# A change to a kernel

A Trainium2 kernel in raw Bass. Each change is traced through the code before it is run; then its result is given, and at the end why.

## The inputs

From the reference program:

~~~python
kernel_name = 'mk_conv_preact_d1_conv_nchw256_d2cb5a'
_drawn_inputs = setup_inputs
def setup_inputs(seed: int = 0):
    np.random.seed(seed)
    _w = jnp.asarray
    def _rec_inputs():
        import jax
        import jax.numpy as jnp
        _gk = jax.random.key(seed)
        x = -0.0003957 + 1 * jax.random.normal(jax.random.fold_in(_gk, 1), (16, 256, 56, 56), jnp.float32)
        return x
    x = _rec_inputs()
    def _L0_conv_setup():
        import jax, jax.numpy as jnp
        import numpy as np
        DIM, K, B, H, W = (256, 7, 16, 56, 56)
        EPS = 1e-05
        def _conv(x, w, pad, groups=1):
            return jax.lax.conv_general_dilated(x, w, window_strides=(1, 1), padding=[(pad, pad), (pad, pad)], dimension_numbers=('NCHW', 'OIHW', 'NCHW'), feature_group_count=groups)
        def _bn(x, g, b, m, v):
            scale = g / jnp.sqrt(v + EPS)
            bias = b - m * scale
            return x * scale[None, :, None, None] + bias[None, :, None, None]
        def _silu(x):
            return x * jax.nn.sigmoid(x)
        key = jax.random.key(seed)
        ks = jax.random.split(key, 12)
        f = lambda k_, shp, s=0.05: jax.random.normal(k_, shp, jnp.float32) * s
        d = {'x': jax.random.normal(ks[0], (B, DIM, H, W), jnp.float32), 'w3': f(ks[1], (DIM, DIM, 3, 3)), 'g1': 1.0 + f(ks[2], (DIM,)), 'b1': f(ks[3], (DIM,)), 'm1': f(ks[4], (DIM,)), 'v1': jax.random.uniform(ks[4], (DIM,), jnp.float32) + 0.5, 'w1': f(ks[5], (DIM, DIM, 1, 1)), 'g2': 1.0 + f(ks[6], (DIM,)), 'b2': f(ks[7], (DIM,)), 'm2': f(ks[8], (DIM,)), 'v2': jax.random.uniform(ks[8], (DIM,), jnp.float32) + 0.5, 'dw7': f(ks[9], (DIM, 1, 7, 7)), 'dwk': f(ks[10], (DIM, 1, K, K)), 'g3': 1.0 + f(ks[11], (DIM,)), 'b3': f(ks[11], (DIM,)), 'm3': f(ks[11], (DIM,)), 'v3': jax.random.uniform(ks[11], (DIM,), jnp.float32) + 0.5}
        return d
    _L0_conv_all = _L0_conv_setup()
    _L0_conv_in = {k: v for k, v in _L0_conv_all.items() if k in ('w3', 'g1', 'b1', 'm1', 'v1', 'w1', 'g2', 'b2', 'm2', 'v2', 'dw7', 'dwk', 'g3', 'b3', 'm3', 'v3', )}
    del _L0_conv_all
    return {
        "x": x,
        "L0_conv_w3": _L0_conv_in["w3"],
        "L0_conv_g1": _L0_conv_in["g1"],
        "L0_conv_b1": _L0_conv_in["b1"],
        "L0_conv_m1": _L0_conv_in["m1"],
        "L0_conv_v1": _L0_conv_in["v1"],
        "L0_conv_w1": _L0_conv_in["w1"],
        "L0_conv_g2": _L0_conv_in["g2"],
        "L0_conv_b2": _L0_conv_in["b2"],
        "L0_conv_m2": _L0_conv_in["m2"],
        "L0_conv_v2": _L0_conv_in["v2"],
        "L0_conv_dw7": _L0_conv_in["dw7"],
        "L0_conv_dwk": _L0_conv_in["dwk"],
        "L0_conv_g3": _L0_conv_in["g3"],
        "L0_conv_b3": _L0_conv_in["b3"],
        "L0_conv_m3": _L0_conv_in["m3"],
        "L0_conv_v3": _L0_conv_in["v3"],
    }
def setup_inputs(seed=0):
    import zlib
    import numpy as np
    out = dict(_drawn_inputs(seed))
    spreads = {}
    factors = {'L0_conv_b1': 3.752,
     'L0_conv_m1': 3.216,
     'L0_conv_g2': 3.666,
     'L0_conv_b2': 3.26,
     'L0_conv_m2': 3.269,
     'L0_conv_b3': 3.17,
     'L0_conv_m3': 3.018}
    for name, (base, spread) in spreads.items():
        noise = np.random.default_rng([zlib.crc32(name.encode()), seed]).standard_normal(out[name].shape)
        drawn = base * np.exp(spread * noise) if base else spread * noise
        out[name] = jnp.asarray(drawn.astype(out[name].dtype))
    for name, factor in factors.items():
        out[name] = (out[name] * factor).astype(out[name].dtype)
    return out
~~~

## The kernel

This version passes the check below. Parts that the changes do not touch are left out, as marked.

~~~python
from contextlib import ExitStack
import numpy as np
import concourse.bass as bass
from concourse import mybir
F32 = mybir.dt.float32
F16 = mybir.dt.float16
ALU = mybir.AluOpType
ACT = mybir.ActivationFunctionType
AXX = mybir.AxisListType.X
P = 128
B, C, H, W = 16, 256, 56, 56
HW = H * W
CT = C // P
GROUP_C = C // 32
GN_EPS = 1e-5
BN_EPS = 1e-5
XS = 32.0
WS = 256.0
K7 = 7
R7 = K7 // 2
STRIPS = 4
SW = W // STRIPS
PITCH = SW + 2 * R7
STRIP_PITCH = (H + R7) * PITCH
REACH = R7 * PITCH + R7
OUT_BLOCKS = -(-((STRIPS - 1) * STRIP_PITCH + PITCH * (H - 1) + SW) // P)
TAP_BLOCKS = 2
assert P + 2 * REACH <= TAP_BLOCKS * P
LEAD = REACH
IN_BLOCKS = OUT_BLOCKS + 1
STRIP = TAP_BLOCKS * P
VEC = STRIP + P
CC = 8
CHUNKS = C // CC
BH = B // 2
IN_BATCHES = -(-IN_BLOCKS // 4)
OUT_BATCHES = -(-OUT_BLOCKS // 4)
KW = 6
WPAD = W + 2
STEP_ROWS = H // 2
X_ROWS = STEP_ROWS + 1
QUADS = STEP_ROWS // 4
N3 = QUADS * W
NT = STEP_ROWS * W
LOW_SIZE = CT * KW * 3 * C + CT * X_ROWS * W
HIGH_SIZE = 4 * CT * NT + 3 * CT * KW * QUADS * WPAD + 2 * N3
def strip_centre():
    return LEAD + P - 1
def build(nc, x, w3, g1, b1, m1, v1, w1, g2, b2, m2, v2, dw7, dwk, g3, b3, m3, v3, ident_d, gmat_d, out):
    root = ExitStack()
    def sb(ctx, name, shape, dt=F32):
        return ctx.enter_context(nc.sbuf_tensor(name, shape, dt))
    def sem(name):
        return root.enter_context(nc.semaphore(name))
    x3 = x.rearrange("b c h w -> b c (h w)")
    out3 = out.rearrange("b c h w -> b c (h w)")
    vec_d = nc.dram_tensor("strip_vectors", [C, 2, VEC], F16, kind="Internal").ap()
    dw_d = nc.dram_tensor("depthwise_out", [B, C, HW], F32, kind="Internal").ap()
    st_d = nc.dram_tensor("gn_stats", [B, C, 2], F32, kind="Internal").ap()
    with root:
        pair = [root.enter_context(nc.psum_tensor(f"pair{i}", [P, 1024], F32)) for i in range(2)]
        bank = [root.enter_context(nc.psum_tensor(f"bank{i}", [P, 512], F32)) for i in (0, 1, 6, 7)]
        bank[2:2] = [pair[i][:, h * 512:(h + 1) * 512] for i in range(2) for h in range(2)]
        mem = Memory()
        mem.ident = sb(root, "ident", [P, P])
        mem.dw_scale = sb(root, "dw_scale", [P, CT])
        mem.scale1 = sb(root, "scale1", [P, CT])
        mem.bias1 = sb(root, "bias1", [P, CT])
        mem.fold3 = sb(root, "fold3", [P, CT])
        mem.bias3 = sb(root, "bias3", [P, CT])
        mem.stp = [sb(root, f"stp{h}", [P, CT, 2]) for h in range(2)]
        mem.mid = sb(root, "mid", [P, 2 * HW + IN_BLOCKS * P])
        mem.low = sb(root, "low", [P, LOW_SIZE])
        mem.high = sb(root, "high", [P, HIGH_SIZE])
        mem.wt, at = view(mem.low, 0, [CT, KW, 3, 2, C], F16)
        mem.X = [view(mem.low, at, [CT, X_ROWS, W])[0], view(mem.mid, 0, [CT, X_ROWS, W])[0]]
        mem.first_loaded = [sem(f"first_image_loaded{h}") for h in range(2)]
        mem.o_stored = [sem(f"depthwise_stored{s}") for s in range(2)]
# ... lines 79 to 82 left out
class Memory:
    pass
def view(region, at, shape, dt=F32):
    n = int(np.prod(shape)) // (1 if dt == F32 else 2)
    flat = region[:, at:at + n]
    if dt != F32:
        flat = flat.bitcast(dt)
    names = "abcdef"[:len(shape)]
    if len(shape) > 1:
        flat = flat.rearrange(f"p ({' '.join(names)}) -> p {' '.join(names)}", **dict(zip(names, shape)))
    return flat, at + n
def half_image(x3, st_d, b, h):
    r = 0 if h == 0 else STEP_ROWS - 1
    rows = x3[bass.ds(b, 1), :, r * W:(r + X_ROWS) * W].rearrange("a (k p) q -> p k (a q)", p=P)
    return rows, st_d[bass.ds(b, 1)].rearrange("a (k p) v -> p k (a v)", p=P)
def wait(eng, sem, value):
    if not isinstance(value, int) or value > 0:
        eng.wait_ge(sem, value)
def depthwise(nc, sb, sem, bank, pair, mem, weights, ident_d, dw7, dwk, x3, vec_d, dw_d, st_d, gmat_d):
    T, BK = bank[0:2], bank[6:8]
    GS = T[0]
    w3, w1, bn1, bn2, bn3 = weights
    ident, dw_scale = mem.ident, mem.dw_scale
    with ExitStack() as ctx:
        gmat = sb(ctx, "gmat", [P, P])
        Xa = [mem.mid[:, s * HW:(s + 1) * HW] for s in range(2)]
        Xp = mem.mid[:, 2 * HW:2 * HW + IN_BLOCKS * P]
        wk, at = view(mem.mid, 0, [CT, KW, 3, C])
        ws, at = view(mem.mid, at, [3, C])
        wh, _ = view(mem.mid, at, [3, C])
        wn, at = view(mem.low, 0, [CT, C, 9])
        wc, at = view(mem.low, at, [CT, C])
        d_shape, s_shape = [2, 2 * CC, IN_BLOCKS * BH], [CC, 2, STRIP]
        d0, at = view(mem.low, at, d_shape, F16)
        s0, _ = view(mem.low, at, s_shape, F16)
        wt = mem.wt
        at, Oc = 0, []
# ... lines 120 to 122 left out
        d1, at = view(mem.high, at, d_shape, F16)
        s1, at = view(mem.high, at, s_shape, F16)
        D, S, Y = [d0, d1], [s0, s1], []
        O, at = view(mem.high, at, [OUT_BLOCKS * P])
# ... lines 127 to 130 left out
        dwa, at = view(mem.high, y_at, [CT, K7 * K7])
        dwb, at = view(mem.high, at, [CT, K7 * K7])
        vec, at = view(mem.high, at, [CT, VEC])
        vech, _ = view(mem.high, at, [CT, 2, VEC], F16)
        dmax, dmin, dinv = (sb(ctx, n, [P, CT]) for n in ("dmax", "dmin", "dinv"))
        pn = sb(ctx, "pn", [P, 3, 4, CT])
        sd, rs, rt, fold = (sb(ctx, n, [P, 3, CT]) for n in ("sd", "rs", "rt", "fold"))
        wmax, wmin, winv = (sb(ctx, n, [P, CT]) for n in ("wmax", "wmin", "winv"))
# ... lines 139 to 144 left out
        one = sb(ctx, "one", [P, 1])
# ... lines 146 to 148 left out
        w_loaded, bn_loaded = sem("w_loaded"), sem("bn_loaded")
        w_step, bn_sqrt = sem("weight_steps"), sem("bn_sqrt")
        wt_full = [sem(f"wt_full{i}") for i in range(2)]
# ... lines 152 to 154 left out
        xp_ready = sem("xp_ready")
        t_full = [sem(f"t_full{i}") for i in range(2)]
        t_high = [sem(f"t_high{i}") for i in range(2)]
        t_low = [sem(f"t_low{i}") for i in range(2)]
        s_loaded = [sem(f"s_loaded{s}") for s in range(2)]
        cv_full = [sem(f"cv_full{i}") for i in range(2)]
        cv_free = [sem(f"cv_free{i}") for i in range(2)]
        bk_full, bk_free, packed = sem("bk_full"), sem("bk_free"), sem("packed")
        o_stored = mem.o_stored
        st_stored = [sem(f"st_stored{s}") for s in range(2)]
        q_pieces, q_aggr, q_gmean = sem("bn_pieces"), sem("bn_aggr"), sem("group_mean")
        q_diff, q_dev, q_gvar = sem("mean_diff"), sem("deviation"), sem("group_var")
        q_var, q_newton = sem("group_var_scaled"), sem("rsqrt_steps")
        q_std, q_rstd = sem("group_std"), sem("group_rstd")
        def chunks(eng, step):
            for n in range(2):
                step(n, 0, n)
            with eng.Fori(1, CHUNKS // 2 - 2) as m:
                step(m * 2, m, 0)
                step(m * 2 + 1, m, 1)
            for n in range(CHUNKS - 4, CHUNKS):
                step(n, n // 2, n % 2)
        def has(n, last):
            return not isinstance(n, int) or n <= last
        def is_step(n, k):
            return isinstance(n, int) and n == k
        def blocks_of(k, count):
            return range(4 * k, min(4 * k + 4, count))
        SLOTS = 2 * CC
        OUT_AT = SLOTS - OUT_BATCHES
        PIECES = 7
        strip_at = [min(STRIPS - 1, (512 * k + 511) // STRIP_PITCH) for k in range(OUT_BATCHES)]
        strip_in = [min(STRIPS - 1, (512 * k + 511 - LEAD + R7) // STRIP_PITCH) for k in range(IN_BATCHES)]
        batch_of = [(s * STRIP_PITCH + (H - 1) * PITCH + SW - 1) // 512 for s in range(STRIPS)]
        BATCHES = [(co, ci, k) for co in range(CT) for k in range(KW) for ci in range(CT)]
        WT_AT = SLOTS - len(BATCHES) // 2
        BN_STEPS = 12
        SCALE_STEPS = BN_STEPS + 8 * CT
        WEIGHT_STEPS = SCALE_STEPS + 11 * CT
        FILTER_STEPS = 11
        block = ctx.enter_context(nc.Block())
        @block.gpsimd
        def _(pool):
            def load_x(n, m, s):
                wait(pool, xp_ready, (n - 1) * STRIPS)
                src = x3[:, bass.ds(n * CC, CC), :].rearrange("b c q -> c b q")
                pool.dma_start(Xa[s], src).then_inc(xa_loaded[s], 16)
            nc.gpsimd.memset(one[:], 1.0).then_inc(s_one, 1)
            ones = one[:].unsqueeze(2).to_broadcast([P, H, SW])
            pool.wait_ge(s_one, 1)
            def pack(n, m, s):
                for k in range(STRIPS):
                    if k == 0:
                        wait(pool, o_stored[s], m * 16)
                    pool.wait_ge(bk_free, n * OUT_BATCHES + batch_of[k] + 1)
                    at = k * STRIP_PITCH
                    src = O[:, at:at + H * PITCH].rearrange("p (y x) -> p y x", x=PITCH)[:, :, 0:SW]
                    dst = Oc[s].rearrange("p (y x) -> p y x", x=W)[:, :, k * SW:(k + 1) * SW]
                    nc.gpsimd.tensor_tensor(dst, src, ones, ALU.mult).then_inc(packed, 1)
            for s in range(2):
                pool.dma_start(Xa[s], x3[:, s * CC:(s + 1) * CC, :].rearrange("b c q -> c b q")
                               ).then_inc(xa_loaded[s], 16)
            nc.gpsimd.memset(Xp, 0.0).then_inc(s_zero, 1)
            for s in range(2):
                load_x(2 + s, 1, s)
            def step(n, m, s):
                if not is_step(n, 0):
                    pack(n - 1, m - 1 + s, 1 - s)
                if has(n, CHUNKS - 5):
                    load_x(n + 4, m + 2, s)
                if is_step(n, CHUNKS - 1):
                    pool.wait_ge(cv_full[1], (CHUNKS - 1) * CC // 2)
                    first_half(0)
            def first_half(h):
                for s in range(2):
                    pool.wait_ge(st_stored[s], 16 * CHUNKS // 2)
                rows, stats = half_image(x3, st_d, 0, h)
                pool.dma_start(mem.X[h].rearrange("p k y x -> p k (y x)"), rows
                               ).then_inc(mem.first_loaded[h], 16)
                pool.dma_start(mem.stp[h][:], stats).then_inc(mem.first_loaded[h], 16)
            chunks(pool, step)
            for i in range(2):
                pool.wait_ge(wt_full[i], len(BATCHES) // 2)
            first_half(1)
            pack(CHUNKS - 1, CHUNKS // 2 - 1, 1)
        @block.sync
        def _(sp):
            with nc.allow_non_contiguous_dma(reason="small"):
                sp.dma_start(dwa, dw7.rearrange("(k p) o y x -> p k (o y x)", p=P)).then_inc(s_dw, 16)
                sp.dma_start(dwb, dwk.rearrange("(k p) o y x -> p k (o y x)", p=P)).then_inc(s_dw, 16)
            sp.dma_start(gmat[:], gmat_d).then_inc(s_const, 16)
            sp.dma_start(ident[:], ident_d).then_inc(s_const, 16)
            sp.wait_ge(s_filter, FILTER_STEPS)
            for k in range(CT):
                sp.dma_start(vec_d[k * P:(k + 1) * P], vech[:, k]).then_inc(s_vec, 16)
            sp.wait_ge(s_vec, 16 * CT)
            def load_strips(n, s):
                v = vec_d[bass.ds(n * CC, CC)]
                src = bass.AP(v.tensor, v.offset, [[1, P], [VEC, CC * 2], [1, STRIP]])
                sp.dma_start(S[s].rearrange("p c z m -> p (c z) m"), src).then_inc(s_loaded[s], 16)
            def store_stats(n, s):
                sp.wait_ge(q_rstd, n + 1)
                dst = st_d[:, bass.ds(n * CC, CC), :].rearrange("b c v -> c b v")
                sp.dma_start(dst, st[s][:]).then_inc(st_stored[s], 16)
            def store_out(n, s):
                sp.wait_ge(packed, n * STRIPS + STRIPS)
                dst = dw_d[:, bass.ds(n * CC, CC), :].rearrange("b c q -> c b q")
                sp.dma_start(dst, Oc[s]).then_inc(o_stored[s], 16)
            for s in range(2):
                load_strips(s, s)
            with nc.allow_non_contiguous_dma(reason="one value per channel"):
                for i, bns in enumerate((bn1, bn2, bn3)):
                    for j, a in enumerate(bns):
                        sp.dma_start(pn[:, i, j, :], a.rearrange("(k p) -> p k", p=P)).then_inc(bn_loaded, 16)
            for s in range(2):
                store_stats(s, s)
            sp.dma_start(wn.rearrange("p k i t -> p k (i t)"),
                         w3.rearrange("(k p) i y x -> p k (i y x)", p=P)).then_inc(w_loaded, 16)
            sp.dma_start(wc, w1.rearrange("(k p) i y x -> p k (i y x)", p=P)).then_inc(w_loaded, 16)
            def step(n, m, s):
                if has(n, CHUNKS - 3):
                    store_stats(n + 2, s)
                    sp.wait_ge(cv_full[1], (n + 1) * (CC // 2))
                    load_strips(n + 2, s)
                if not is_step(n, 0):
                    store_out(n - 1, 1 - s)
            chunks(sp, step)
            store_out(CHUNKS - 1, 1)
            for s in range(2):
                sp.wait_ge(st_stored[s], 16 * CHUNKS // 2)
        @block.tensor
        def _(pe):
            def group_mean(n):
                wait(pe, t_low[0], n * (IN_BATCHES // 2))
                pe.wait_ge(q_aggr, n + 1)
                nc.tensor.matmul(GS[:, 0:1], gmat[:], mv[:, 0:1], start=True, stop=True).then_inc(q_gmean, 1)
            def group_var(n):
                pe.wait_ge(q_dev, n + 1)
                nc.tensor.matmul(GS[:, 1:2], gmat[:], dev[:, 1:2], start=True, stop=True).then_inc(q_gvar, 1)
            def transpose_in(n, k):
                if k == 0:
                    pe.wait_ge(q_var, n + 1)
                if k == 0 or strip_in[k] > strip_in[k - 1]:
                    pe.wait_ge(xp_ready, n * STRIPS + strip_in[k] + 1)
                wait(pe, t_low[k % 2], n * (IN_BATCHES // 2) + k // 2)
                for j, b in enumerate(blocks_of(k, IN_BLOCKS)):
                    last = nc.tensor.transpose(T[k % 2][:, j * P:(j + 1) * P], Xp[:, b * P:(b + 1) * P], ident[:])
                last.then_inc(t_full[k % 2], 1)
            def transpose_out(n, s, k):
                if k == 0:
                    for i in range(2):
                        pe.wait_ge(cv_free[i], (n + 1) * (CC // 2))
                wait(pe, bk_free, n * OUT_BATCHES + k - 1)
                for j, b in enumerate(blocks_of(k, OUT_BLOCKS)):
                    last = nc.tensor.transpose(BK[k % 2][:, j * P:(j + 1) * P], Y[s][:, b, :], ident[:])
                last.then_inc(bk_full, 1)
            def convolve(n, s, c, h):
                if c == 0 and h == 0:
                    for i in range(2):
                        pe.wait_ge(t_low[i], (n + 1) * (IN_BATCHES // 2))
                    pe.wait_ge(s_loaded[s], (n - s) * 8 + 16)
                if h == 0:
                    wait(pe, cv_free[c % 2], n * (CC // 2) + c // 2)
                acc = pair[c % 2][:, h * 512:h * 512 + OUT_BLOCKS * BH]
                for z, (hs, hd) in enumerate(((0, 0), (0, 1), (1, 0))):
# ... lines 320 to 324 left out
                if h == 1:
                    last.then_inc(cv_full[c % 2], 1)
            def weights_batch(n):
                co, ci, k = BATCHES[n]
                if n == 0:
                    pe.wait_ge(w_step, WEIGHT_STEPS)
                pe.wait_ge(t_low[n % 2], CHUNKS * (IN_BATCHES // 2))
                wait(pe, wt_low[n % 2], n // 2)
                for d in range(3):
                    last = nc.tensor.transpose(T[n % 2][:, d * P:(d + 1) * P],
                                               wk[:, co, k, d, ci * P:(ci + 1) * P], ident[:])
                last.then_inc(wt_full[n % 2], 1)
            pe.wait_ge(s_const, 32)
            group_mean(0)
# ... lines 339 to 362 left out
        def _(act):
            def take_high(n, s, k):
                nb = len(blocks_of(k, IN_BLOCKS))
                act.wait_ge(t_full[k % 2], n * (IN_BATCHES // 2) + k // 2 + 1)
                dst = D[s][:, 0, :, 4 * k * BH:(4 * k + nb) * BH].rearrange("p g (k b) -> p k g b", b=BH)
                src = T[k % 2][:, 0:nb * P].rearrange("p (k g b) -> p k g b", g=2 * CC, b=BH)
                nc.scalar.copy(dst, src).then_inc(t_high[k % 2], 1)
            def take_conv(n, s, c):
                act.wait_ge(cv_full[c % 2], n * (CC // 2) + c // 2 + 1)
                dst = Y[s][:, :, c * B:(c + 1) * B].rearrange("p k (h b) -> p h k b", b=BH)
                src = pair[c % 2][:].rearrange("p (h q) -> p h q", h=2)[:, :, 0:OUT_BLOCKS * BH]
                nc.scalar.copy(dst, src.rearrange("p h (k b) -> p h k b", b=BH)).then_inc(cv_free[c % 2], 1)
            def take_out(n, k):
                if k == 0 or strip_at[k] > strip_at[k - 1]:
                    wait(act, packed, n * STRIPS - STRIPS + strip_at[k] + 1)
                act.wait_ge(bk_full, n * OUT_BATCHES + k + 1)
                blocks = blocks_of(k, OUT_BLOCKS)
                dst = O[:, blocks[0] * P:(blocks[-1] + 1) * P].rearrange("p (k m) -> p k m", m=P)
                src = BK[k % 2][:, 0:len(blocks) * P].rearrange("p (k m) -> p k m", m=P)
                nc.scalar.copy(dst, src[:, :, ::-1]).then_inc(bk_free, 1)
            def group_std(n):
                act.wait_ge(q_var, n + 1)
                nc.scalar.activation(std[:], var[:], ACT.Sqrt).then_inc(q_std, 1)
            def weights_high(n):
                co, ci, k = BATCHES[n]
                act.wait_ge(wt_full[n % 2], n // 2 + 1)
                nc.scalar.copy(wt[:, ci, k, :, 0, co * P:(co + 1) * P],
                               T[n % 2][:, 0:3 * P].rearrange("p (d m) -> p d m", m=P)).then_inc(wt_high[n % 2], 1)
            group_std(0)
            for k in range(IN_BATCHES):
                take_high(0, 0, k)
            group_std(1)
            act.wait_ge(w_step, 1)
            nc.scalar.activation(sd[:], pn[:, :, 3, :], ACT.Sqrt).then_inc(bn_sqrt, 1)
            act.wait_ge(s_vec, 16 * CT)
            def step(n, m, s):
                for j in range(SLOTS):
                    if j % 2 == 1:
                        take_conv(n, s, j // 2)
                    if not is_step(n, 0) and j >= OUT_AT:
                        take_out(n - 1, j - OUT_AT)
                    if has(n, CHUNKS - 2) and j < IN_BATCHES:
                        take_high(n + 1, 1 - s, j)
                    if has(n, CHUNKS - 3) and j == 12:
                        group_std(n + 2)
                    if is_step(n, CHUNKS - 1) and j >= WT_AT:
                        for i in range(2):
                            weights_high(2 * (j - WT_AT) + i)
            chunks(act, step)
            for k in range(OUT_BATCHES):
                take_out(CHUNKS - 1, k)
        @block.vector
        def _(dve):
            def stat_piece(n, m, s, k):
                if k == 0:
                    dve.wait_ge(xa_loaded[s], m * 16 + 16)
                size = HW // PIECES
                nc.vector.bn_stats(bn[:, k, :], Xa[s][:, k * size:(k + 1) * size]).then_inc(q_pieces, 1)
            def stat_pieces_done(n):
                dve.wait_ge(q_pieces, (n + 1) * PIECES)
            def stat_aggregate(n):
                nc.vector.bn_aggr(mv[:], bn[:].rearrange("p k v -> p (k v)")).then_inc(q_aggr, 1)
            def stat_deviation(n, m, s):
                dve.wait_ge(q_gmean, n + 1)
                wait(dve, st_stored[s], m * 16)
                wait(dve, xp_ready, n * STRIPS)
                nc.vector.tensor_scalar(neg[:], GS[:, 0:1], -1.0, None, ALU.mult)
                nc.vector.tensor_tensor(dev[:, 0:1], mv[:, 0:1], GS[:, 0:1], ALU.subtract).then_inc(q_diff, 1)
                dve.wait_ge(q_diff, n + 1)
                nc.vector.scalar_tensor_tensor(dev[:, 1:2], dev[:, 0:1], dev[:, 0:1], mv[:, 1:2],
                                               ALU.mult, ALU.add).then_inc(q_dev, 1)
            def stat_variance(n):
                dve.wait_ge(q_gvar, n + 1)
                nc.vector.tensor_scalar(var[:], GS[:, 1:2], GN_EPS, 1.0 / (XS * XS),
                                        ALU.add, ALU.mult).then_inc(q_var, 1)
            def stat_scale(n, s):
                r, t, u = (newton[:, i:i + 1] for i in range(3))
                dve.wait_ge(q_std, n + 1)
                nc.vector.reciprocal(r, std[:]).then_inc(q_newton, 1)
                dve.wait_ge(q_newton, n * 4 + 1)
                nc.vector.scalar_tensor_tensor(t, r, r, var[:], ALU.mult, ALU.mult).then_inc(q_newton, 1)
# ... lines 444 to 449 left out
            def normalise(n, s, k):
                if k == 0 and not is_step(n, 0):
                    dve.wait_ge(t_full[(IN_BATCHES - 1) % 2], n * (IN_BATCHES // 2))
                lo, hi = max(0, k * SW - R7), min(W, (k + 1) * SW + R7)
                skip = lo - (k * SW - R7)
                at = LEAD - R7 + k * STRIP_PITCH
                dst = Xp[:, at:at + H * PITCH].rearrange("p (y x) -> p y x", x=PITCH)[:, :, skip:skip + hi - lo]
                src = Xa[s].rearrange("p (y x) -> p y x", x=W)[:, :, lo:hi]
                nc.vector.tensor_scalar(dst, src, neg[:], st[s][:, 1:2], ALU.add, ALU.mult).then_inc(xp_ready, 1)
            def take_low(n, s, k):
                nb = len(blocks_of(k, IN_BLOCKS))
                dve.wait_ge(t_high[k % 2], n * (IN_BATCHES // 2) + k // 2 + 1)
                high, low = (D[s][:, z, :, 4 * k * BH:(4 * k + nb) * BH].rearrange("p g (k b) -> p k g b", b=BH)
                             for z in range(2))
                src = T[k % 2][:, 0:nb * P].rearrange("p (k g b) -> p k g b", g=2 * CC, b=BH)
                nc.vector.tensor_tensor(low, src, high, ALU.subtract).then_inc(t_low[k % 2], 1)
            def prepare_filters():
                done = 0
                def link(ins, hold=True):
                    nonlocal done
                    ins.then_inc(s_filter, 1)
                    done += 1
                    if hold:
                        dve.wait_ge(s_filter, done)
                link(nc.vector.memset(vec, 0.0), False)
                dve.wait_ge(s_dw, 32)
# ... lines 476 to 493 left out
            def link(ins, hold=True):
                nonlocal done
                ins.then_inc(w_step, 1)
                done += 1
                if hold:
                    dve.wait_ge(w_step, done)
            def bn_variance():
                dve.wait_ge(bn_loaded, 16 * 12)
                link(ts(pn[:, :, 3, :], pn[:, :, 3, :], BN_EPS, None, ALU.add), False)
            def prepare_bn():
                var = pn[:, :, 3, :]
                dve.wait_ge(bn_sqrt, 1)
                link(v.reciprocal(rs[:], sd[:]))
                link(tt(rt[:], rs[:], rs[:], ALU.mult))
                link(tt(rt[:], rt[:], var, ALU.mult))
                link(ts(rt[:], rt[:], -0.5, 1.5, ALU.mult, ALU.add))
                link(tt(rs[:], rs[:], rt[:], ALU.mult))
                link(tt(fold[:], rs[:], pn[:, :, 0, :], ALU.mult))
                link(tt(pn[:, :, 2, :], pn[:, :, 2, :], fold[:], ALU.mult))
                link(tt(pn[:, :, 1, :], pn[:, :, 1, :], pn[:, :, 2, :], ALU.subtract))
                link(tt(mem.bias1[:], pn[:, 0, 1, :], pn[:, 1, 1, :], ALU.add), False)
                link(v.tensor_copy(mem.bias3[:], pn[:, 2, 1, :]), False)
                link(v.tensor_copy(mem.fold3[:], fold[:, 2, :]), False)
                assert done == BN_STEPS
            def scale_weights(k):
                if k == 0:
                    dve.wait_ge(w_loaded, 32)
                link(ts(wn[:, k], wn[:, k], fold[:, 0, k:k + 1], None, ALU.mult))
                link(stt(wn[:, k, :, 4], wc[:, k], fold[:, 1, k:k + 1], wn[:, k, :, 4], ALU.mult, ALU.add))
                flat = wn[:, k].rearrange("p i t -> p (i t)")
                one = slice(k, k + 1)
                link(v.tensor_reduce(wmax[:, one], flat, AXX, ALU.max), False)
                link(v.tensor_reduce(wmin[:, one], flat, AXX, ALU.min))
                link(stt(wmax[:, one], wmin[:, one], -1.0, wmax[:, one], ALU.mult, ALU.max))
                link(ts(wmax[:, one], wmax[:, one], 1e-30, None, ALU.max))
                link(ts(mem.scale1[:, one], wmax[:, one], 1.0 / (WS * XS), None, ALU.mult), False)
                link(v.reciprocal(winv[:, one], wmax[:, one]))
                assert done == BN_STEPS + 8 * (k + 1)
            def transform_weights(k):
                if k == 0:
                    dve.wait_ge(t_full[(IN_BATCHES - 1) % 2], CHUNKS * (IN_BATCHES // 2))
                one = slice(k, k + 1)
                taps = wn[:, k].rearrange("p i (y x) -> p y x i", x=3)
                link(ts(wk[:, k, 5], taps[:, 2], winv[:, one], WS, ALU.mult, ALU.mult), False)
                link(ts(wk[:, k, 0], taps[:, 0], winv[:, one], WS / 4, ALU.mult, ALU.mult), False)
                link(ts(wh, taps[:, 1], winv[:, one], WS / 6, ALU.mult, ALU.mult))
                link(ts(ws, wk[:, k, 5], -1.0 / 6, None, ALU.mult))
                link(stt(ws, wk[:, k, 0], -4.0 / 6, ws, ALU.mult, ALU.add))
                link(tt(wk[:, k, 1], ws, wh, ALU.subtract), False)
                link(tt(wk[:, k, 2], ws, wh, ALU.add))
                link(ts(ws, wk[:, k, 5], 1.0 / 6, None, ALU.mult))
                link(stt(ws, wk[:, k, 0], 1.0 / 6, ws, ALU.mult, ALU.add))
                link(stt(wk[:, k, 3], wh, 0.5, ws, ALU.mult, ALU.add), False)
                link(stt(wk[:, k, 4], wh, -0.5, ws, ALU.mult, ALU.add))
                assert done == SCALE_STEPS + 11 * (k + 1)
            def weights_low(n):
                co, ci, k = BATCHES[n]
                dve.wait_ge(wt_high[n % 2], n // 2 + 1)
                dst = wt[:, ci, k, :, :, co * P:(co + 1) * P]
                nc.vector.tensor_tensor(dst[:, :, 1], T[n % 2][:, 0:3 * P].rearrange("p (d m) -> p d m", m=P),
                                        dst[:, :, 0], ALU.subtract).then_inc(wt_low[n % 2], 1)
            prepare_filters()
            for k in range(PIECES):
# ... lines 557 to 578 left out
            def step(n, m, s):
# ... lines 580 to 593 left out
                            stat_scale(n + 2, s)
                            for k in range(STRIPS):
                                normalise(n + 2, s, k)
                    if is_step(n, CHUNKS - 1) and j >= WT_AT:
                        for i in range(2):
                            weights_low(2 * (j - WT_AT) + i)
                if is_step(n, 0):
                    prepare_bn()
                if is_step(n, CHUNKS - 4) or is_step(n, CHUNKS - 3):
                    scale_weights(n - CHUNKS + 4)
                if is_step(n, CHUNKS - 2):
                    for k in range(CT):
                        transform_weights(k)
            chunks(dve, step)
def dense(nc, sb, sem, bank, mem, x3, dw_d, st_d, out3):
    ctx = ExitStack()
    with ctx:
        wt, stp = mem.wt, mem.stp
        dw_scale, scale1, bias1, fold3, bias3 = mem.dw_scale, mem.scale1, mem.bias1, mem.fold3, mem.bias3
        X = mem.X
        at, xn, tmp, small = CT * X_ROWS * W, [], [], []
# ... lines 615 to 623 left out
        at, dwt, xr, y, rep, U, Uf = 0, [], [], [], [], [], []
# ... lines 625 to 650 left out
        ORDER = (1, 2, 3, 4, 0, 5)
        HALVES = 2
        PER = KW // HALVES
        T_STEPS = 6
        def slot_bank(g, i):
            return bank[(g * KW + i) % 8]
        def images(eng, image):
            image(0, True)
            with eng.Fori(1, B - 1) as b:
                image(b, True)
            image(B - 1, False)
        def previous(b, h, c):
            if c == 1:
                return b * 2 + h, h, b, 0
            if isinstance(b, int) and b == 0 and h == 0:
                return None
            return b * 2 + h - 1, 1 - h, (b if h else b - 1), 1
        block = ctx.enter_context(nc.Block())
        @block.sync
        def _(sp):
            def load_x(b, h):
                rows, stats = half_image(x3, st_d, b, h)
                sp.dma_start(X[h].rearrange("p k y x -> p k (y x)"), rows).then_inc(x_loaded[h], 16)
                sp.dma_start(stp[h][:], stats).then_inc(x_loaded[h], 16)
            def load_tile(b, h, c):
                k = b * 2 + h
                wait(sp, z_ready[c], k)
                src = dw_d[bass.ds(b, 1), c * P:(c + 1) * P, h * NT:(h + 1) * NT]
                sp.dma_start(dwt[c][:], src.rearrange("a p q -> p (a q)")).then_inc(dwt_loaded[c], 16)
                wait(sp, sum_ready[c], k)
                src = x3[bass.ds(b, 1), c * P:(c + 1) * P, h * NT:(h + 1) * NT]
                sp.dma_start(xr[c][:], src.rearrange("a p q -> p (a q)")).then_inc(xr_loaded[c], 16)
            def store(k, h, b, c):
                sp.wait_ge(sum_ready[c], k + 1)
                dst = out3[bass.ds(b, 1), c * P:(c + 1) * P, h * NT:(h + 1) * NT]
                sp.dma_start(dst.rearrange("a p q -> p (a q)"), rep[c][:]).then_inc(out_stored[c], 16)
            def image(b, more):
                for h in range(2):
                    if more:
                        for c in range(CT):
                            sp.wait_ge(xn_ready[c], b * 2 + h + 1)
                        load_x(b + 1, h)
                    for c in range(CT):
                        load_tile(b, h, c)
                        if before := previous(b, h, c):
                            store(*before)
            for s in range(2):
                sp.wait_ge(mem.o_stored[s], 16 * CHUNKS // 2)
            images(sp, image)
            store(2 * B - 1, 1, B - 1, 1)
            for c in range(CT):
                sp.wait_ge(out_stored[c], 16 * 2 * B)
        @block.gpsimd
        def _(pool):
            def add_residual(k, h, b, c):
                pool.wait_ge(f_ready[c], k + 1)
                pool.wait_ge(xr_loaded[c], k * 16 + 16)
                nc.gpsimd.tensor_tensor(rep[c][:], rep[c][:], xr[c][:], ALU.add).then_inc(sum_ready[c], 1)
            for c in range(CT):
                nc.gpsimd.memset(xn[c][:, 0:STEP_ROWS + 3:STEP_ROWS + 2, :], 0.0).then_inc(pad_zero, 1)
                nc.gpsimd.memset(xn[c][:, 1:X_ROWS + 1, 0:WPAD:WPAD - 1], 0.0).then_inc(pad_zero, 1)
            def image(b, more):
                for h in range(2):
                    for c in range(CT):
                        if before := previous(b, h, c):
                            add_residual(*before)
            images(pool, image)
            add_residual(2 * B - 1, 1, B - 1, 1)
        @block.tensor
        def _(pe):
            def image(b, more):
                for h in range(2):
                    start = isinstance(b, int) and b == 0 and h == 0
                    for c in range(CT):
                        pe.wait_ge(u_low[c], 1 if start else (b * 2 + h + 1) * HALVES)
                    for c in range(CT):
                        g = h * CT + c
                        for i, k in enumerate(ORDER):
                            if start and c == 0 and i == 2:
                                for ci in range(CT):
                                    pe.wait_ge(u_low[ci], HALVES)
                            j, back = (i - 2, 1) if i >= 2 else (i + 4, 2)
                            if j == KW - 1:
                                wait(pe, y_ready[(g - back) % CT], b * 2 + (g - back) // CT + 1)
                            else:
                                wait(pe, free[ORDER[j]], b * 4 + g - back + 1)
                            acc = slot_bank(g, i)[:, 0:N3]
                            n = 0
                            for ci in range(CT):
                                for dx in range(3):
                                    for zw, zx in ((0, 0), (0, 1), (1, 0)):
                                        last = nc.tensor.matmul(
                                            acc, wt[:, ci, k, dx, zw, c * P:(c + 1) * P],
                                            U[h][:, zx, ci, k, :, dx:dx + W],
                                            start=(n == 0), stop=(n == 9 * CT - 1))
                                        n += 1
                            last.then_inc(full[k], 1)
            images(pe, image)
        @block.scalar
        def _(act):
            def normalise(b, h, c):
                if c == 0:
                    first = isinstance(b, int) and b == 0
                    act.wait_ge(mem.first_loaded[h] if first else x_loaded[h], 32 if first else b * 32)
                wait(act, u_ready[c], (b * 2 + h) * HALVES)
                nc.scalar.activation(xn[c][:, 1:X_ROWS + 1, 1:W + 1], X[h][:, c], ACT.Identity,
                                     bias=stp[h][:, c, 0:1], scale=stp[h][:, c, 1:2]).then_inc(xn_ready[c], 1)
            def take_high(k, h, c, half):
                act.wait_ge(u_ready[c], k * HALVES + half + 1)
                wait(act, full[ORDER[-1]], k * CT - CT)
                ks = slice(half * PER, (half + 1) * PER)
                nc.scalar.copy(U[h][:, 0, c, ks].rearrange("p k y x -> p (k y x)"),
                               Uf[c][:, ks].rearrange("p k y x -> p (k y x)")).then_inc(u_high[c], 1)
            def take_product(b, h, c, i):
                k = ORDER[i]
                act.wait_ge(full[k], b * 4 + h * CT + c + 1)
                wait(act, y_ready[c], b * 2 + h)
                nc.scalar.copy(first[c][i // 2][:].rearrange("p y x -> p (y x)"),
                               slot_bank(h * CT + c, i)[:, 0:N3]).then_inc(free[k], 1)
            def activate_first(k, h, b, c):
                act.wait_ge(y_ready[c], k + 1)
                wait(act, out_stored[c], k * 16)
                nc.scalar.activation(rep[c][:], y[c][:].rearrange("p q r x -> p (q r x)"), ACT.Silu,
                                     bias=bias1[:, c:c + 1], scale=scale1[:, c:c + 1]).then_inc(rep_ready[c], 1)
            def activate_last(k, h, b, c):
                act.wait_ge(z_ready[c], k + 1)
                nc.scalar.activation(rep[c][:], rep[c][:], ACT.Silu, bias=bias3[:, c:c + 1],
                                     scale=fold3[:, c:c + 1]).then_inc(f_ready[c], 1)
            for c in range(CT):
                normalise(0, 0, c)
            for half in range(HALVES):
                for c in range(CT):
                    take_high(0, 0, c, half)
            for c in range(CT):
                normalise(0, 1, c)
            def image(b, more):
                for h in range(2):
                    for c in range(CT):
                        before = previous(b, h, c)
                        if before:
                            activate_first(*before)
                        take_product(b, h, c, 0)
                        if more or h == 0:
                            take_high(b * 2 + h + 1, 1 - h, c, 0)
                        if before:
                            activate_last(*before)
                        take_product(b, h, c, 2)
                        if more or h == 0:
                            take_high(b * 2 + h + 1, 1 - h, c, 1)
                        if more:
                            normalise(b + 1, h, c)
            images(act, image)
            activate_first(2 * B - 1, 1, B - 1, 1)
            activate_last(2 * B - 1, 1, B - 1, 1)
# ... lines 805 to 836 left out
            def take_low(k, h, c, half):
                dve.wait_ge(u_high[c], k * HALVES + half + 1)
                ks = slice(half * PER, (half + 1) * PER)
                high, low = (U[h][:, z, c, ks].rearrange("p k y x -> p (k y x)") for z in range(2))
                nc.vector.tensor_tensor(low, Uf[c][:, ks].rearrange("p k y x -> p (k y x)"), high,
                                        ALU.subtract).then_inc(u_low[c], 1)
            def product(h, c, i):
                return slot_bank(h * CT + c, i)[:, 0:N3].rearrange("p (y x) -> p y x", x=W)
# ... lines 845 to 854 left out
            def rows(b, h, c):
                (p, r), (q, s) = (x[:] for x in sums), (x[:] for x in diffs)
                dve.wait_ge(free[ORDER[3]], b * 4 + h * CT + c + 1)
                wait(dve, rep_ready[c], b * 2 + h)
                stt = nc.vector.scalar_tensor_tensor
                nc.vector.tensor_tensor(y[c][:, :, 0], p, r, ALU.add).then_inc(y_part[c], 1)
                stt(y[c][:, :, 3], s, 8.0, q, ALU.mult, ALU.add).then_inc(y_part[c], 1)
                stt(y[c][:, :, 1], s, 2.0, q, ALU.mult, ALU.add)
                stt(y[c][:, :, 2], r, 4.0, p, ALU.mult, ALU.add)
# ... lines 864 to 872 left out
            def add_depthwise(k, h, b, c):
                dve.wait_ge(rep_ready[c], k + 1)
                dve.wait_ge(dwt_loaded[c], k * 16 + 16)
                nc.vector.scalar_tensor_tensor(rep[c], dwt[c], dw_scale[:, c:c + 1], rep[c], ALU.mult, ALU.add
                                               ).then_inc(z_ready[c], 1)
# ... lines 878 to 903 left out
_NAMES = ["x"] + ["L0_conv_" + n for n in ("w3", "g1", "b1", "m1", "v1", "w1", "g2", "b2", "m2", "v2",
                                           "dw7", "dwk", "g3", "b3", "m3", "v3")]
def kernel(**inputs):
# ... lines 907 to 917 left out
    for name in _NAMES + list(consts):
        a = _np.ascontiguousarray(inputs[name] if name in inputs else consts[name])
        arrays[f"in_{name}"] = a
        args.append(nc.dram_tensor(f"in_{name}", a.shape, _mybir.dt.from_np(a.dtype), kind="ExternalInput").ap())
    args.append(nc.dram_tensor("out_0", (B, C, H, W), F32, kind="ExternalOutput").ap())
# ... lines 923 to 926 left out
~~~

## The check

Each version is built for the chip and then run in the instruction-level simulator with its race detector on. The run must end, and the outputs must be finite and agree with the reference within bounds. A version can fail by a data race, a semaphore race, a deadlock, NaN or inf, wrong values, a read of memory that it has not written, or a refusal by the build. The simulator fills memory that was never written with NaN and refuses most reads of bytes that still belong to an earlier tile.

## Change 1, to the kernel above

~~~diff
--- before.py
+++ after.py
@@ -107,9 +107,10 @@
         gmat = sb(ctx, "gmat", [P, P])
         Xa = [mem.mid[:, s * HW:(s + 1) * HW] for s in range(2)]
         Xp = mem.mid[:, 2 * HW:2 * HW + IN_BLOCKS * P]
-        wk, at = view(mem.mid, 0, [CT, KW, 3, C])
-        ws, at = view(mem.mid, at, [3, C])
-        wh, _ = view(mem.mid, at, [3, C])
+        ws, at = view(mem.mid, 0, [3, C])
+        wh, at = view(mem.mid, at, [3, C])
+        wk, _ = view(mem.mid, at, [CT, KW, 3, C])
+        assert at + KW * 3 * C <= 2 * HW
         wn, at = view(mem.low, 0, [CT, C, 9])
         wc, at = view(mem.low, at, [CT, C])
         d_shape, s_shape = [2, 2 * CC, IN_BLOCKS * BH], [CC, 2, STRIP]
@@ -189,8 +190,7 @@
         BATCHES = [(co, ci, k) for co in range(CT) for k in range(KW) for ci in range(CT)]
         WT_AT = SLOTS - len(BATCHES) // 2
         BN_STEPS = 12
-        SCALE_STEPS = BN_STEPS + 8 * CT
-        WEIGHT_STEPS = SCALE_STEPS + 11 * CT
+        WEIGHT_STEPS = BN_STEPS + (8 + 11) * CT
         FILTER_STEPS = 11
         block = ctx.enter_context(nc.Block())
         @block.gpsimd
@@ -222,21 +222,7 @@
                     pack(n - 1, m - 1 + s, 1 - s)
                 if has(n, CHUNKS - 5):
                     load_x(n + 4, m + 2, s)
-                if is_step(n, CHUNKS - 1):
-                    pool.wait_ge(cv_full[1], (CHUNKS - 1) * CC // 2)
-                    first_half(0)
-            def first_half(h):
-                for s in range(2):
-                    pool.wait_ge(st_stored[s], 16 * CHUNKS // 2)
-                rows, stats = half_image(x3, st_d, 0, h)
-                pool.dma_start(mem.X[h].rearrange("p k y x -> p k (y x)"), rows
-                               ).then_inc(mem.first_loaded[h], 16)
-                pool.dma_start(mem.stp[h][:], stats).then_inc(mem.first_loaded[h], 16)
             chunks(pool, step)
-            for i in range(2):
-                pool.wait_ge(wt_full[i], len(BATCHES) // 2)
-            first_half(1)
-            pack(CHUNKS - 1, CHUNKS // 2 - 1, 1)
         @block.sync
         def _(sp):
             with nc.allow_non_contiguous_dma(reason="small"):
@@ -278,10 +264,20 @@
                     load_strips(n + 2, s)
                 if not is_step(n, 0):
                     store_out(n - 1, 1 - s)
+            def first_half(h):
+                rows, stats = half_image(x3, st_d, 0, h)
+                sp.dma_start(mem.X[h].rearrange("p k y x -> p k (y x)"), rows
+                             ).then_inc(mem.first_loaded[h], 16)
+                sp.dma_start(mem.stp[h][:], stats).then_inc(mem.first_loaded[h], 16)
             chunks(sp, step)
-            store_out(CHUNKS - 1, 1)
+            sp.wait_ge(cv_full[1], (CHUNKS - 1) * CC // 2)
             for s in range(2):
                 sp.wait_ge(st_stored[s], 16 * CHUNKS // 2)
+            first_half(0)
+            for i in range(2):
+                sp.wait_ge(wt_full[i], len(BATCHES) // 2)
+            first_half(1)
+            store_out(CHUNKS - 1, 1)
         @block.tensor
         def _(pe):
             def group_mean(n):
@@ -515,37 +511,42 @@
                 link(v.tensor_copy(mem.bias3[:], pn[:, 2, 1, :]), False)
                 link(v.tensor_copy(mem.fold3[:], fold[:, 2, :]), False)
                 assert done == BN_STEPS
-            def scale_weights(k):
-                if k == 0:
-                    dve.wait_ge(w_loaded, 32)
-                link(ts(wn[:, k], wn[:, k], fold[:, 0, k:k + 1], None, ALU.mult))
-                link(stt(wn[:, k, :, 4], wc[:, k], fold[:, 1, k:k + 1], wn[:, k, :, 4], ALU.mult, ALU.add))
+            def scale_weights(k, part):
                 flat = wn[:, k].rearrange("p i t -> p (i t)")
                 one = slice(k, k + 1)
-                link(v.tensor_reduce(wmax[:, one], flat, AXX, ALU.max), False)
-                link(v.tensor_reduce(wmin[:, one], flat, AXX, ALU.min))
-                link(stt(wmax[:, one], wmin[:, one], -1.0, wmax[:, one], ALU.mult, ALU.max))
-                link(ts(wmax[:, one], wmax[:, one], 1e-30, None, ALU.max))
-                link(ts(mem.scale1[:, one], wmax[:, one], 1.0 / (WS * XS), None, ALU.mult), False)
-                link(v.reciprocal(winv[:, one], wmax[:, one]))
-                assert done == BN_STEPS + 8 * (k + 1)
-            def transform_weights(k):
-                if k == 0:
-                    dve.wait_ge(t_full[(IN_BATCHES - 1) % 2], CHUNKS * (IN_BATCHES // 2))
+                if part == 0:
+                    dve.wait_ge(w_loaded, 32)
+                    link(ts(wn[:, k], wn[:, k], fold[:, 0, k:k + 1], None, ALU.mult))
+                    link(stt(wn[:, k, :, 4], wc[:, k], fold[:, 1, k:k + 1], wn[:, k, :, 4], ALU.mult, ALU.add))
+                if part == 1:
+                    link(v.tensor_reduce(wmax[:, one], flat, AXX, ALU.max), False)
+                if part == 2:
+                    link(v.tensor_reduce(wmin[:, one], flat, AXX, ALU.min))
+                    link(stt(wmax[:, one], wmin[:, one], -1.0, wmax[:, one], ALU.mult, ALU.max))
+                    link(ts(wmax[:, one], wmax[:, one], 1e-30, None, ALU.max))
+                    link(ts(mem.scale1[:, one], wmax[:, one], 1.0 / (WS * XS), None, ALU.mult), False)
+                    link(v.reciprocal(winv[:, one], wmax[:, one]))
+            def transform_weights(k, part):
                 one = slice(k, k + 1)
                 taps = wn[:, k].rearrange("p i (y x) -> p y x i", x=3)
-                link(ts(wk[:, k, 5], taps[:, 2], winv[:, one], WS, ALU.mult, ALU.mult), False)
-                link(ts(wk[:, k, 0], taps[:, 0], winv[:, one], WS / 4, ALU.mult, ALU.mult), False)
-                link(ts(wh, taps[:, 1], winv[:, one], WS / 6, ALU.mult, ALU.mult))
-                link(ts(ws, wk[:, k, 5], -1.0 / 6, None, ALU.mult))
-                link(stt(ws, wk[:, k, 0], -4.0 / 6, ws, ALU.mult, ALU.add))
-                link(tt(wk[:, k, 1], ws, wh, ALU.subtract), False)
-                link(tt(wk[:, k, 2], ws, wh, ALU.add))
-                link(ts(ws, wk[:, k, 5], 1.0 / 6, None, ALU.mult))
-                link(stt(ws, wk[:, k, 0], 1.0 / 6, ws, ALU.mult, ALU.add))
-                link(stt(wk[:, k, 3], wh, 0.5, ws, ALU.mult, ALU.add), False)
-                link(stt(wk[:, k, 4], wh, -0.5, ws, ALU.mult, ALU.add))
-                assert done == SCALE_STEPS + 11 * (k + 1)
+                if k == 0 and part == 0:
+                    dve.wait_ge(xp_ready, CHUNKS * STRIPS)
+                if part == 0:
+                    link(ts(wk[:, k, 5], taps[:, 2], winv[:, one], WS, ALU.mult, ALU.mult), False)
+                    link(ts(wk[:, k, 0], taps[:, 0], winv[:, one], WS / 4, ALU.mult, ALU.mult), False)
+                if part == 1:
+                    link(ts(wh, taps[:, 1], winv[:, one], WS / 6, ALU.mult, ALU.mult))
+                    link(ts(ws, wk[:, k, 5], -1.0 / 6, None, ALU.mult))
+                if part == 2:
+                    link(stt(ws, wk[:, k, 0], -4.0 / 6, ws, ALU.mult, ALU.add))
+                    link(tt(wk[:, k, 1], ws, wh, ALU.subtract), False)
+                    link(tt(wk[:, k, 2], ws, wh, ALU.add))
+                if part == 3:
+                    link(ts(ws, wk[:, k, 5], 1.0 / 6, None, ALU.mult))
+                    link(stt(ws, wk[:, k, 0], 1.0 / 6, ws, ALU.mult, ALU.add))
+                if part == 4:
+                    link(stt(wk[:, k, 3], wh, 0.5, ws, ALU.mult, ALU.add), False)
+                    link(stt(wk[:, k, 4], wh, -0.5, ws, ALU.mult, ALU.add))
             def weights_low(n):
                 co, ci, k = BATCHES[n]
                 dve.wait_ge(wt_high[n % 2], n // 2 + 1)
@@ -597,14 +598,37 @@
                     if is_step(n, CHUNKS - 1) and j >= WT_AT:
                         for i in range(2):
                             weights_low(2 * (j - WT_AT) + i)
+                    if is_step(n, CHUNKS - 4) and j == 8:
+                        scale_weights(1, 0)
+                    if is_step(n, CHUNKS - 3) and j == 8:
+                        scale_weights(0, 2)
+                    if is_step(n, CHUNKS - 2):
+                        if j % 2 == 0 and j < 10:
+                            transform_weights(0, j // 2)
+                        if j == 9:
+                            scale_weights(1, 2)
+                        if j == 10:
+                            dve.wait_ge(t_full[(IN_BATCHES - 1) % 2], CHUNKS * (IN_BATCHES // 2))
+                            for part in range(5):
+                                transform_weights(1, part)
+                            assert done == WEIGHT_STEPS
                 if is_step(n, 0):
                     prepare_bn()
-                if is_step(n, CHUNKS - 4) or is_step(n, CHUNKS - 3):
-                    scale_weights(n - CHUNKS + 4)
-                if is_step(n, CHUNKS - 2):
-                    for k in range(CT):
-                        transform_weights(k)
+                if is_step(n, 1):
+                    scale_weights(0, 0)
+                if is_step(n, CHUNKS - 4):
+                    scale_weights(0, 1)
+                if is_step(n, CHUNKS - 3):
+                    scale_weights(1, 1)
             chunks(dve, step)
+            for k in range(STRIPS):
+                if k == 0:
+                    dve.wait_ge(o_stored[1], (CHUNKS // 2 - 1) * 16)
+                dve.wait_ge(bk_free, (CHUNKS - 1) * OUT_BATCHES + batch_of[k] + 1)
+                at = k * STRIP_PITCH
+                nc.vector.tensor_copy(Oc[1].rearrange("p (y x) -> p y x", x=W)[:, :, k * SW:(k + 1) * SW],
+                                      O[:, at:at + H * PITCH].rearrange("p (y x) -> p y x", x=PITCH)[:, :, 0:SW]
+                                      ).then_inc(packed, 1)
 def dense(nc, sb, sem, bank, mem, x3, dw_d, st_d, out3):
     ctx = ExitStack()
     with ctx:
~~~

### Trace

1. The diff, in order.
   - Views: `ws`, `wh` move to words 0 to 1536 of `mem.mid`, and `wk` to 1536 onward, with an assert.
   - Constants: `SCALE_STEPS` goes; `WEIGHT_STEPS` is rewritten.
   - Pool: `first_half` and the last `pack` are removed.
   - SP: `first_half(0)`, `first_half(1)` and their waits are added after `chunks`; `store_out(31)` comes last.
   - DVE: `scale_weights` and `transform_weights` are split into parts and spread over steps 1, 28, 29, 30.
   - DVE tail: the last pack becomes four `tensor_copy` from `O` to `Oc[1]`, incrementing `packed`.

2. Numbers. PITCH = 20, STRIP_PITCH = 1180, OUT_BLOCKS = 37, IN_BLOCKS = 38, IN_BATCHES = OUT_BATCHES = 10, CHUNKS = 32, SLOTS = 16, OUT_AT = 6, WT_AT = 4. `Xa` covers words 0 to 6272 of `mem.mid`, and `Xp` 6272 to 11136. `wk[:, 0]` is 1536 to 6144 and `wk[:, 1]` 6144 to 10752. The assert reads 1536 + 4608 = 6144 <= 6272 and holds.

3. Does `transform_weights(0, 0)` at step 30, j = 0, overwrite live `Xa`? The last load is chunk 31. Its statistics and four `normalise` calls run in step 29 (`normalise(n + 2, s, k)`). The wait `xp_ready >= CHUNKS * STRIPS` = 128 counts every normalise, so both `Xa` slots are read out. `wk[:, 0]` ends below `Xp`, which PE still transposes for chunk 31. Closed by the 128 wait.

4. `wk[:, 1]` covers `Xp`. At j = 10 the wait is `t_full[1] >= 160`, which is transpose batch 9 of chunk 31. PE completes matmuls in program order, so batch 8 is done as well. ACT takes batch 9 of chunk 31 at j = 9 of the same step, so the wait can be met. No fault here.

5. Step counts. `prepare_bn` ends at 12. `scale_weights` links 2 + 1 + 5 = 8 per k, and `transform_weights` 2 + 2 + 3 + 2 + 2 = 11. The total is 12 + 16 + 22 = 50 = `WEIGHT_STEPS`. All parts are issued by step 30, j = 10: k = 0 scaling at steps 1, 28, 29; k = 1 at 28, 29, 30; k = 0 transforms at j = 0, 2, 4, 6, 8. None lies in the `Fori`, which covers n = 2 to 27, since `is_step` needs an int. The assert passes.

6. Are DVE's own dependencies held? `wmax` is linked with False at the end of step 28, but the `wmin` link in part 2 holds to a count that includes it. `wk[:, k, 5]` and `wk[:, k, 0]` are unheld, then the `wh` link holds past both before `ws` reads them. `transform_weights(1, 1)` rewrites `wh` after the held last link of k = 0. The `w_loaded` wait moves to the end of step 1; SP issues those loads before its own steps, after `store_stats(1)`, which needs only the statistics of chunks 0 and 1. The DVE prologue holding them is partly left out, but `step` starts from `n + 2`. These hold.

7. Moved half-image loads. `X[0]` is words 9216 to 12464 of `mem.low`, over the tail of `D[0]` (5120 to 9984) and `S[0]` (9984 to 12032). SP waits `cv_full[1] >= 31*8//2` = 124, the last convolution of chunk 30, the last user of slot 0. `X[1]` is words 0 to 3248 of `mem.mid`, over `ws`, `wh` and part of `wk`. SP waits both `wt_full` at 12, and PE's first weight batch waits `w_step >= 50`, so those reads and writes are finished. Both `st_stored` waits travelled along. SP order causes no cycle: nothing awaited there depends on `store_out(31)`.

8. The DVE tail as data. `Oc[1]` was last stored by `store_out(29)`, the 15th store of slot 1; the wait is 15 * 16 = 240. Reads of `O` wait for `bk_free` at 310 + `batch_of[k]` + 1, with `batch_of` = 2, 4, 6, 9, hence 313, 315, 317, 320. `tensor_copy` SBUF to SBUF is legal on VectorE.

9. The DVE tail as a semaphore. `packed` used to be raised by Pool alone. Now Pool raises it through chunk 30, and DVE for chunk 31. Can DVE's first increment come before Pool's last ones? Pool runs `pack(30)` in its step 31: strips 0 to 3 bring `packed` to 121, 122, 123, 124. DVE's strip 0 waits only for `o_stored[1] >= 240` and `bk_free >= 313`.
   - The first says that `store_out(29)` finished, which needed `packed >= 120`.
   - The second says that ACT finished `take_out(31, 2)`. With `strip_at` = 0, 0, 1, 1, 2, 2, 3, ..., that call waits `packed >= 31*4 - 4 + 1 + 1` = 122.
   
   So when DVE passes, only strips 0 and 1 of Pool's chunk 30 are known complete. Strips 2 and 3 may be in flight, and DVE's increment may land before theirs.

10. Which waits can be met wrongly? `take_out(31, 4)` waits 123 as proof that Pool has read strip 2 out of `O`; Pool's 122 plus DVE's strip 0 reaches it. `take_out(31, 6)` and SP's `store_out(30)`, `sp.wait_ge(packed, n * STRIPS + STRIPS)`, wait 124. The latter must mean that `Oc[0]` is complete, yet the DVE increment can stand in for Pool's strip 3.

11. Does another edge order DVE behind Pool's strip 3? Pool's strip 3 waits `bk_free >= 310`, which puts Pool after ACT and gives DVE nothing about Pool's completion. DVE's last waits in step 31 are on `wt_high`, coming from ACT and PE weight work; ACT's own `packed` waits before `take_out(31, 2)` stop at 122. `o_stored[0]` for chunk 30 is not waited by DVE. The left-out lines of DVE's `step` precede the tail; during step 31 the chunk-31 `take_out` calls have not been issued, and no printed wait there concerns Pool's last pack. The engines are separate instruction streams ordered only by semaphores, as the Trainium skill's big-picture page on the architecture states. Likely timing gives Pool a head start, but that is not an order.

12. Weighing. Layout, counts and the moved loads hold. The finding is `packed`, a counter with two incrementing engines whose increments are unordered around the waits at 123 and 124. A detector of semaphore ordering should report it whatever the simulated timing. The premature overwrite of `O` or early store of `Oc[0]` is its consequence and needs an unlucky schedule. The forecast is a semaphore race at the end of the depthwise phase.

Verdict before the run: it fails with a semaphore race (chance of passing: 8 in 100).

### Result

The version failed with a semaphore race.

~~~text
SemaphoreRace: DVE (I-3602) increments semaphore 137:packed from 124 to 125 and is not ordered after SP (I-320)'s wait for it >= 124, which can be met by Pool (I-187) (incremented it to 123), Pool (I-189) (incremented it to 124) and also by Pool (I-187) (incremented it to 123) and this update: on hardware the wait may pass after either.
~~~

## Trying a fix

Steps 9 and 10 found it: SP's wait at 124 in `store_out(30)` counts Pool's increments to 123 and 124, and DVE's (124 to 125) follows neither. DVE must first wait for all 124; one line there also protects ACT's waits at 123 and 124.

~~~diff
--- before.py
+++ after.py
@@ -625,4 +625,5 @@
                 if k == 0:
                     dve.wait_ge(o_stored[1], (CHUNKS // 2 - 1) * 16)
+                    dve.wait_ge(packed, (CHUNKS - 1) * STRIPS)
                 dve.wait_ge(bk_free, (CHUNKS - 1) * OUT_BATCHES + batch_of[k] + 1)
                 at = k * STRIP_PITCH
~~~

DVE's four increments, 125 to 128, now follow Pool's 121 to 124, which the waits of ACT and SP count, so neither wait can be met early. Pool's last pack needs only `bk_free` up to 310 and an earlier store, neither of which depends on the DVE tail, so no cycle appears. No memory or step count changes. The remaining risk is a second fault in the moved loads or in left-out lines that the first report hid. Chance of passing: 87 in 100.

The patched version passed the check.

The run confirms that the `packed` race is gone and that no other fault shows in this check; the patched version was not run on a chip. The patch cures the fault. DVE's strips 0 and 1 can no longer be copied while Pool still packs strips 2 and 3 of chunk 30. A counter of its own for the DVE tail, awaited by `store_out(31)`, would be another place to mend it.

## Why change 1 failed

The rule behind the message: an increment that a wait does not count, but that can meet it in place of a counted one, must be ordered after that wait or after the increments that the wait counted. Before the change one engine raised `packed`, so Pool's program order put the last pack behind all earlier ones. A chip could be harmed: engines are independent streams joined only by semaphores, so SP could store `Oc[0]` before strip 3 is written. That needs Pool to lag behind DVE, and was not run.

The trace in hindsight. The forecast before the first run was right, and steps 9 and 10 decided it. Step 11 rested partly on left-out DVE lines; the message settles that no edge there orders DVE after SP's wait. The other hazard of step 10, the 123 wait of `take_out(31, 4)`, is not named by the message but follows from the same lines, and the added wait closes it as well. The closed checks on layout, step counts, moved loads and `Oc[1]` fit the patched version, which keeps all of those lines and passes.

To carry over. When the last trip of a counted handoff moves to another engine but keeps the old semaphore, list every wait on that counter and check that the new engine's first increment is ordered after the wait or after all of the old engine's increments that the wait counts.
